# Wider first bank and relocated low-rank transpose in the last pair's projection, an earlier PSUM release between steps, and an earlier split of the LoRA B matrix

A Trainium2 kernel in raw Bass, reviewed for correctness before it was run.

## The reference

~~~python
import numpy as np
import jax
import jax.numpy as jnp
def _softmax(x, axis=-1):
    return jax.nn.softmax(x, axis=axis)
def _gelu(x):
    return jax.nn.gelu(x, approximate=True)
def _silu(x):
    return jax.nn.silu(x)
def _sigmoid(x):
    return jax.nn.sigmoid(x)
def _layernorm(x, axis=-1, eps=1e-05):
    m = jnp.mean(x, axis=axis, keepdims=True)
    v = jnp.var(x, axis=axis, keepdims=True)
    return (x - m) / jnp.sqrt(v + eps)
def _scatter_add(tgt, idx, src, axis=0):
    return tgt.at[idx].add(src)
def _segment_sum(src, seg, n):
    return jax.ops.segment_sum(src, seg, n)
kernel_name = 'mk_adaln_ffn_d1_seqx_r4_e3015e'
def setup_inputs(seed: int=0):
    np.random.seed(seed)
    _w = jnp.asarray
    def _rec_inputs():
        import jax
        import jax.numpy as jnp
        _rk = jax.random.key(seed)
        x = -7.109e-05 + 0.9999 * jax.random.normal(jax.random.fold_in(_rk, 1), (64, 64, 1024), jnp.float32)
        _lenS = 64 - jax.random.randint(jax.random.fold_in(_rk, 7), (64,), 0, max(1, 64 // 4) + 1, jnp.int32)
        _lenS2 = 64 - jax.random.randint(jax.random.fold_in(_rk, 8), (64,), 0, max(1, 64 // 4) + 1, jnp.int32)
        itok_B_0_15 = jax.random.randint(jax.random.fold_in(_rk, 11), (64,), 0, 16, jnp.int32)
        return (x, itok_B_0_15)
    x, itok_B_0_15 = _rec_inputs()
    def _L0_cond_setup():
        import jax, jax.numpy as jnp
        import numpy as np
        NUM_CONDITIONS = 16
        IN_CH = 64
        OUT_CH = 64
        B = 64
        T = 1024
        key = jax.random.key(seed)
        k_x, k_w, k_c = jax.random.split(key, 3)
        x = jax.random.normal(k_x, (B, IN_CH, T), dtype=jnp.float32)
        bound = float(np.sqrt(6.0 / IN_CH))
        weights = jax.random.uniform(k_w, (NUM_CONDITIONS, IN_CH, OUT_CH), dtype=jnp.float32, minval=-bound, maxval=bound)
        condition = jax.random.randint(k_c, (B,), 0, NUM_CONDITIONS, dtype=jnp.int64)
        return {'x': x, 'weights': weights, 'condition': condition}
    _L0_cond_all = _L0_cond_setup()
    _L0_cond_in = {k: v for k, v in _L0_cond_all.items() if k in ('weights',)}
    del _L0_cond_all
    def _L0_ffn_setup():
        import jax, jax.numpy as jnp
        import numpy as np
        B, S, D_IN, D_OUT = (2, 512, 1024, 1024)
        E, K, R = (8, 2, 16)
        SCALING = 32.0 / 16.0
        key = jax.random.key(seed)
        ks = jax.random.split(key, 6)
        x = jax.random.normal(ks[0], (B, S, D_IN), dtype=jnp.float32)
        gate_w = jax.random.normal(ks[1], (E, D_IN), dtype=jnp.float32) * 0.02
        base_w = jax.random.normal(ks[2], (D_OUT, D_IN), dtype=jnp.float32) * 0.02
        base_b = jax.random.normal(ks[3], (D_OUT,), dtype=jnp.float32) * 0.02
        lora_A = jax.random.normal(ks[4], (E, R, D_IN), dtype=jnp.float32) * 0.02
        lora_B = jax.random.normal(ks[5], (E, D_OUT, R), dtype=jnp.float32) * 0.02
        return {'x': x, 'gate_w': gate_w, 'base_w': base_w, 'base_b': base_b, 'lora_A': lora_A, 'lora_B': lora_B}
    _L0_ffn_all = _L0_ffn_setup()
    _L0_ffn_in = {k: v for k, v in _L0_ffn_all.items() if k in ('gate_w', 'base_w', 'base_b', 'lora_A', 'lora_B')}
    del _L0_ffn_all
    return {'x': x, 'itok_B_0_15': itok_B_0_15, 'L0_cond_weights': _L0_cond_in['weights'], 'L0_ffn_gate_w': _L0_ffn_in['gate_w'], 'L0_ffn_base_w': _L0_ffn_in['base_w'], 'L0_ffn_base_b': _L0_ffn_in['base_b'], 'L0_ffn_lora_A': _L0_ffn_in['lora_A'], 'L0_ffn_lora_B': _L0_ffn_in['lora_B']}
def reference(x, itok_B_0_15, L0_cond_weights, L0_ffn_gate_w, L0_ffn_base_w, L0_ffn_base_b, L0_ffn_lora_A, L0_ffn_lora_B):
    import jax
    import jax.numpy as jnp
    def _L0_cond_ref(x, weights, condition):
        import jax, jax.numpy as jnp
        import numpy as np
        NUM_CONDITIONS = 16
        IN_CH = 64
        OUT_CH = 64
        B = 64
        T = 1024
        W = weights[condition]
        return jnp.einsum('bct,bcd->bdt', x, W)
    def _L0_ffn_ref(x, gate_w, base_w, base_b, lora_A, lora_B):
        import jax, jax.numpy as jnp
        import numpy as np
        B, S, D_IN, D_OUT = (2, 512, 1024, 1024)
        E, K, R = (8, 2, 16)
        SCALING = 32.0 / 16.0
        gate_logits = jnp.einsum('bsd,ed->bse', x, gate_w)
        weights, selected = jax.lax.top_k(gate_logits, K)
        weights = jax.nn.softmax(weights.astype(jnp.float32), axis=2).astype(x.dtype)
        result = jnp.einsum('bsd,od->bso', x, base_w) + base_b
        w_full = jnp.sum(jax.nn.one_hot(selected, E, dtype=x.dtype) * weights[..., None], axis=2)
        low = jnp.einsum('bsd,erd->ebsr', x, lora_A)
        lora_out = jnp.einsum('ebsr,eor,bse->bso', low, lora_B, w_full)
        result = result + SCALING * lora_out
        return result
    x = x + _L0_ffn_ref(_L0_cond_ref(x, L0_cond_weights, itok_B_0_15), L0_ffn_gate_w, L0_ffn_base_w, L0_ffn_base_b, L0_ffn_lora_A, L0_ffn_lora_B)
    return x
_drawn_inputs = setup_inputs
def setup_inputs(seed=0):
    import zlib
    import numpy as np
    out = dict(_drawn_inputs(seed))
    spreads = {}
    factors = {'L0_ffn_base_b': 4.057}
    for name, (base, spread) in spreads.items():
        noise = np.random.default_rng([zlib.crc32(name.encode()), seed]).standard_normal(out[name].shape)
        drawn = base * np.exp(spread * noise) if base else spread * noise
        out[name] = jnp.asarray(drawn.astype(out[name].dtype))
    for name, factor in factors.items():
        out[name] = (out[name] * factor).astype(out[name].dtype)
    return out
~~~

## The kernel before

This version passed the check below.

~~~python
from contextlib import ExitStack
import concourse.bass as bass
from concourse import mybir
ALU = mybir.AluOpType
ACT = mybir.ActivationFunctionType
F32 = mybir.dt.float32
F32R = mybir.dt.float32r
I32 = mybir.dt.int32
AX_X = mybir.AxisListType.X
P = 128
TOP_K = 2
SCALING = 32.0 / 16.0
def adaln_ffn_kernel(
    nc: bass.Bass,
    x: bass.AP,
    condition: bass.AP,
    cond_w: bass.AP,
    proj_w: bass.AP,
    lora_b: bass.AP,
    base_b: bass.AP,
    out: bass.AP,
):
    B, CH, T = x.shape
    O = out.shape[2]
    ER = lora_b.shape[0]
    N = proj_w.shape[1]
    NE = N - O - ER
    RANK = ER // NE
    KT = T // P
    CONDITIONS = cond_w.shape[1] // CH
    PAIRS = B * CH // P
    HALF_K = KT // 2
    SQ = 32
    QUARTERS = P // SQ
    assert cond_w.shape[0] == P
    assert 2 * CH == P and ER == P and T == 2 * 512 and PAIRS % 4 == 0 and O == T
    BW = 384
    BANKS = [(0, BW), (BW, 2 * BW), (2 * BW, N)]
    TAIL = O - 2 * BW
    RANKS = (TAIL, TAIL + ER)
    GATES = (TAIL + ER, TAIL + ER + NE)
    assert GATES[1] <= 512 and BW + P <= 512
    x_pairs = x.rearrange("(n two) c t -> n (two c) t", two=2)
    w_blocks = proj_w.rearrange("(k p) n -> k p n", p=P)
    out_pairs = out.rearrange("(n two) c o -> n (two c) o", two=2)
    with ExitStack() as ctx:
        def sb(name, shape, dt):
            return ctx.enter_context(nc.sbuf_tensor(name, shape, dt))
        def sem(name):
            return ctx.enter_context(nc.semaphore(name))
        w_raw = sb("w_raw", [P, KT, N], F32)
        w_hi = sb("w_hi", [P, KT, N], F32R)
        w_lo = sb("w_lo", [P, KT, N], F32R)
        lb_raw = sb("lb_raw", [P, O], F32)
        lb_hi = sb("lb_hi", [P, O], F32R)
        lb_lo = sb("lb_lo", [P, O], F32R)
        bias = sb("bias", [P, O], F32)
        cw = sb("cw", [P, cond_w.shape[1]], F32)
        cw_parts = sb("cw_parts", [P, 2, cond_w.shape[1]], F32R)
        cond_sb = sb("cond_sb", [1, B], I32)
        ident = sb("ident", [P, P], F32)
        zeros = sb("zeros", [P, P], F32)
        earlier = sb("earlier", [P, NE, NE], F32)
        x_sb = sb("x_sb", [P, 4, T], F32)
        x_parts = sb("x_parts", [P, 2, 2, T], F32R)
        w_pair = sb("w_pair", [P, 2, P], F32)
        w_sel = sb("w_sel", [P, 2, 2, P], F32R)
        y_rest = w_raw[0:CH, 0:2, 0:T]
        y_sum = w_raw[0:CH, 2:4, 0:T]
        res = w_raw[:, 4:8, 0:O]
        y_moved = sb("y_moved", [P, QUARTERS, KT, SQ], F32)
        y_turned = sb("y_turned", [P, QUARTERS, KT, SQ], F32)
        y_hi = sb("y_hi", [P, 2, KT, P], F32R)
        y_lo = sb("y_lo", [P, 2, KT, P], F32R)
        logits_sb = sb("logits_sb", [P, NE], F32)
        top = sb("top", [P, 1], F32)
        below = sb("below", [P, NE], F32)
        exps = sb("exps", [P, NE], F32)
        greater = sb("greater", [P, NE, NE], F32)
        ties = sb("ties", [P, NE, NE], F32)
        rank = sb("rank", [P, NE], F32)
        chosen = sb("chosen", [P, NE], F32)
        sum_exps = sb("sum_exps", [P, 1], F32)
        scale = sb("scale", [P, 1], F32)
        gate = sb("gate", [P, NE], F32)
        low = sb("low", [P, ER], F32)
        lowT_hi = sb("lowT_hi", [P, P], F32R)
        lowT_lo = sb("lowT_lo", [P, P], F32R)
        acc = ctx.enter_context(nc.psum_tensor("acc", [P, 2, 3, 512], F32))
        mixed = ctx.enter_context(nc.psum_tensor("mixed", [P, 2, 512], F32))
        cond_in = sem("cond_in")
        cw_in = sem("cw_in")
        w_in = [sem(f"w_in{k}") for k in range(KT)]
        lb_in = sem("lb_in")
        bias_in = sem("bias_in")
        x_in = [sem(f"x_in{i}") for i in range(4)]
        stored = [sem(f"stored{i}") for i in range(4)]
        w_hi_ready = sem("w_hi_ready")
        w_ready = sem("w_ready")
        lb_hi_ready = sem("lb_hi_ready")
        lb_ready = sem("lb_ready")
        zeros_ready = sem("zeros_ready")
        w_zero = sem("w_zero")
        w_first = sem("w_first")
        first_lower = sem("first_lower")
        first_upper = sem("first_upper")
        cw_hi_ready = sem("cw_hi_ready")
        cw_ready = sem("cw_ready")
        ident_zero = sem("ident_zero")
        consts_ready = sem("consts_ready")
        mix_done = sem("mix_done")
        x_hi_ready = sem("x_hi_ready")
        x_split = sem("x_split")
        sel_ready = sem("sel_ready")
        rest_ready = sem("rest_ready")
        sum_done = sem("sum_done")
        moved = sem("moved")
        turned = sem("turned")
        y_hi_ready = sem("y_hi_ready")
        y_ready = sem("y_ready")
        proj_done = sem("proj_done")
        logits_ready = sem("logits_ready")
        top_ready = sem("top_ready")
        below_ready = sem("below_ready")
        exp_ready = sem("exp_ready")
        compared = sem("compared")
        ties_ready = sem("ties_ready")
        ahead_ready = sem("ahead_ready")
        rank_ready = sem("rank_ready")
        chosen_ready = sem("chosen_ready")
        sum_exps_ready = sem("sum_exps_ready")
        scale_ready = sem("scale_ready")
        gate_ready = sem("gate_ready")
        low_ready = sem("low_ready")
        lowT_done = sem("lowT_done")
        lowT_hi_ready = sem("lowT_hi_ready")
        lowT_ready = sem("lowT_ready")
        lora_done = sem("lora_done")
        bias_added = sem("bias_added")
        res_ready = sem("res_ready")
        def turned_half(h):
            return y_turned[:, :, h * HALF_K:(h + 1) * HALF_K, :].rearrange("p g k m -> p k g m")
        def lowT_block(c):
            return acc[:, c % 2, 0, BW:BW + P]
        block = ctx.enter_context(nc.Block())
        LOOPS = (PAIRS - 8) // 4
        LAST = PAIRS - 1
        WARM = 12
        CW_HALVES = (slice(0, CONDITIONS * CH // 2), slice(CONDITIONS * CH // 2, CONDITIONS * CH))
        @block.sync
        def _(sp):
            sp.dma_start(cond_sb[:, :], condition).then_inc(cond_in, 16)
            def load_x(j, c):
                sp.dma_start(x_sb[:, c % 4, :], x_pairs[4 * j + c]).then_inc(x_in[c % 4], 16)
            load_x(0, 0)
            for k in range(KT):
                sp.dma_start(w_raw[:, k, :], w_blocks[k]).then_inc(w_in[k], 16)
                if k == 0:
                    load_x(0, 1)
            load_x(0, 2)
            load_x(0, 3)
            sp.dma_start(lb_raw[:, :], lora_b).then_inc(lb_in, 16)
            sp.dma_start(bias[:, :], base_b.partition_broadcast(P)).then_inc(bias_in, 16)
            def store(j, c):
                sp.wait_ge(res_ready, 4 * j + c + 1)
                sp.dma_start(out_pairs[4 * j + c], res[:, c % 4, :]).then_inc(stored[c % 4], 16)
            def step(j, c):
                sp.wait_ge(bias_added, 4 * j + c)
                load_x(j, c + 3)
                store(j, c - 1)
            for n in (1, 2, 3):
                step(0, n)
            with sp.Fori(0, LOOPS) as j:
                for u in (4, 5, 6, 7):
                    step(j, u)
            step(0, PAIRS - 4)
            for n in range(PAIRS - 4, LAST):
                store(0, n)
            sp.wait_ge(res_ready, PAIRS)
            sp.dma_start(out_pairs[LAST, :, 0:BW], res[:, LAST % 4, 0:BW]).then_inc(stored[LAST % 4], 16)
            sp.dma_start(out_pairs[LAST, :, 2 * BW:O], res[:, LAST % 4, 2 * BW:O]).then_inc(stored[LAST % 4], 16)
            sp.wait_ge(res_ready, PAIRS + 1)
            sp.dma_start(out_pairs[LAST, :, BW:2 * BW], res[:, LAST % 4, BW:2 * BW]).then_inc(stored[LAST % 4], 16)
            for i in range(4):
                sp.wait_ge(stored[i], 16 * (PAIRS // 4 + (2 if i == LAST % 4 else 0)))
        @block.gpsimd
        def _(pool):
            nc.gpsimd.memset(zeros[:, :], 0.0).then_inc(zeros_ready, 1)
            nc.gpsimd.memset(w_pair[:, :, :], 0.0).then_inc(w_zero, 1)
            nc.gpsimd.memset(ident[:, :], 0.0).then_inc(ident_zero, 1)
            nc.gpsimd.memset(earlier[:, :, :], 0.0).then_inc(ident_zero, 1)
            pool.wait_ge(ident_zero, 2)
            for e in range(1, NE):
                nc.gpsimd.memset(earlier[:, e, 0:e], 1.0).then_inc(consts_ready, 1)
            nc.gpsimd.affine_select(out=ident[:, :], in_=ident[:, :], compare_op=ALU.not_equal, fill=1.0, base=0,
                                    pattern=[[-1, P]], channel_multiplier=1).then_inc(consts_ready, 1)
            def select(j, c):
                pool.wait_ge(mix_done, 8 * j + 2 * (c - 2) + 2)
                for b in range(2):
                    cond = pool.value_load(cond_sb[0:1, bass.ds(8 * j + 2 * c + b, 1)], min_val=0,
                                           max_val=CONDITIONS - 1)
                    nc.gpsimd.tensor_copy(w_sel[:, c % 2, b, :].rearrange("p (h d) -> p h d", d=CH),
                                          cw_parts[:, :, bass.ds(cond * CH, CH)]).then_inc(sel_ready, 1)
            def add_bias(j, c):
                if c >= 4:
                    pool.wait_ge(stored[c % 4], 16 * (j + c // 4))
                pool.wait_ge(mix_done, 8 * j + 2 * c + 2)
                pool.wait_ge(x_in[c % 4], 16 * (j + c // 4 + 1))
                nc.gpsimd.tensor_tensor(res[:, c % 4, :], x_sb[:, c % 4, :], bias[:, :], ALU.add) \
                    .then_inc(bias_added, 1)
            pool.wait_ge(cond_in, 16)
            lower = [pool.value_load(cond_sb[0:1, 2 * c:2 * c + 1], min_val=0, max_val=CONDITIONS - 1)
                     for c in range(2)]
            pool.wait_ge(cw_in, 16)
            pool.wait_ge(w_zero, 1)
            for c in range(2):
                nc.gpsimd.tensor_copy(w_pair[0:CH, c, 0:CH], cw[0:CH, bass.ds(lower[c] * CH, CH)]) \
                    .then_inc(first_lower, 1)
            pool.wait_ge(first_lower, 2)
            pool.wait_ge(cw_ready, 2)
            select(0, 2)
            pool.wait_ge(bias_in, 16)
            def step(j, c, ahead=True):
                pool.wait_ge(low_ready, 4 * j + c)
                add_bias(j, c - 1)
                if ahead:
                    select(j, c + 2)
            for n in (1, 2, 3, 4):
                step(0, n)
            with pool.Fori(0, LOOPS) as j:
                for u in (5, 6, 7, 8):
                    step(j, u)
            for n in range(PAIRS - 3, PAIRS):
                step(0, n, ahead=(n + 2 < PAIRS))
            add_bias(0, LAST)
        @block.scalar
        def _(act):
            act.dma_start(cw[:, :], cond_w).then_inc(cw_in, 16)
            def w_high(k):
                act.wait_ge(w_in[k], 16)
                cols = slice(0, BW if k == 0 else N)
                nc.scalar.copy(w_hi[:, k, cols], w_raw[:, k, cols]).then_inc(w_hi_ready, 1)
            def y_high_first(c, h):
                act.wait_ge(mix_done, 2 * c + h + 1)
                nc.scalar.copy(y_hi[:, c, h * HALF_K:(h + 1) * HALF_K, :],
                               mixed[:, h, :].rearrange("p (k m) -> p k m", m=P)).then_inc(y_hi_ready, 1)
            def x_high(j, c, first=False):
                act.wait_ge(x_in[c % 4], 16 * (j + c // 4 + 1))
                if not first:
                    act.wait_ge(mix_done, 8 * j + 2 * (c - 2) + 2)
                for b in range(2):
                    half = slice(b * CH, (b + 1) * CH)
                    nc.scalar.copy(x_parts[half, c % 2, b, :], x_sb[half, c % 4, :]).then_inc(x_hi_ready, 1)
            def rest(j, c, b):
                act.wait_ge(mix_done, 8 * j + 2 * c + b + 1)
                nc.scalar.copy(y_rest[:, b, :], mixed[CH:P, :, :]).then_inc(rest_ready, 1)
            def move(j, c, b, pieces):
                act.wait_ge(sum_done, 8 * j + 2 * (c - 2) + b + 1)
                for i in pieces:
                    g, q = 2 * b + i // QUARTERS, i % QUARTERS
                    piece = y_sum[i // QUARTERS * SQ:(i // QUARTERS + 1) * SQ, b, :]
                    done = nc.scalar.copy(y_moved[q * SQ:(q + 1) * SQ, g, :, :],
                                          piece.rearrange("m (k q a) -> m q k a", q=QUARTERS, a=SQ)[:, q, :, :])
                return done
            def gate_exp(j, c):
                act.wait_ge(below_ready, 4 * j + c + 1)
                nc.scalar.activation(exps[:, :], below[:, :], ACT.Exp).then_inc(exp_ready, 1)
            def lowT_high(j, c):
                act.wait_ge(lowT_done, 4 * j + c + 1)
                if c >= 1:
                    act.wait_ge(lora_done, 4 * j + c)
                nc.scalar.copy(lowT_hi[:, :], lowT_block(c)).then_inc(lowT_hi_ready, 1)
            def y_high(j, c, h):
                act.wait_ge(proj_done, 4 * j + c - 1)
                act.wait_ge(turned, 8 * j + 2 * (c - 2) + h + 1)
                high = y_hi[:, c % 2, h * HALF_K:(h + 1) * HALF_K, :].rearrange("p k (g m) -> p k g m", m=SQ)
                nc.scalar.copy(high, turned_half(h)).then_inc(y_hi_ready, 1)
            act.wait_ge(cw_in, 16)
            for cols in CW_HALVES:
                nc.scalar.copy(cw_parts[:, 0, cols], cw[:, cols]).then_inc(cw_hi_ready, 1)
            y_high_first(0, 0)
            w_high(0)
            y_high_first(0, 1)
            w_high(1)
            w_high(2)
            w_high(3)
            y_high_first(1, 0)
            w_high(4)
            y_high_first(1, 1)
            for k in range(5, KT):
                w_high(k)
            x_high(0, 2, first=True)
            x_high(0, 3, first=True)
            act.wait_ge(w_ready, 2)
            def step(j, c, ahead=True, split=True):
                if ahead:
                    rest(j, c + 1, 0)
                if c == 1:
                    act.wait_ge(lb_in, 16)
                    nc.scalar.copy(lb_hi[:, :], lb_raw[:, :]).then_inc(lb_hi_ready, 1)
                gate_exp(j, c - 1)
                if ahead:
                    if c >= 2:
                        act.wait_ge(turned, 8 * j + 2 * (c - 2) + 2)
                    move(j, c + 1, 0, range(3))
                    rest(j, c + 1, 1)
                    move(j, c + 1, 0, range(3, 8))
                lowT_high(j, c - 1)
                if ahead:
                    move(j, c + 1, 1, range(8)).then_inc(moved, 1)
                    y_high(j, c + 1, 0)
                    y_high(j, c + 1, 1)
                if split:
                    x_high(j, c + 3)
            for n in (1, 2, 3):
                step(0, n)
            with act.Fori(0, LOOPS) as j:
                for u in (4, 5, 6, 7):
                    step(j, u)
            for n in range(PAIRS - 4, PAIRS):
                step(0, n, ahead=(n + 1 < PAIRS), split=(n + 3 < PAIRS))
            gate_exp(0, LAST)
            lowT_high(0, LAST)
        @block.vector
        def _(dve):
            def w_low(k):
                dve.wait_ge(w_hi_ready, k + 1)
                nc.vector.tensor_tensor(w_lo[:, k, :], w_raw[:, k, :], w_hi[:, k, :].bitcast(F32),
                                        ALU.subtract).then_inc(w_ready, 1)
            def y_low_first(c, h):
                dve.wait_ge(y_hi_ready, 2 * c + h + 1)
                ks = slice(h * HALF_K, (h + 1) * HALF_K)
                nc.vector.tensor_tensor(y_lo[:, c, ks, :], mixed[:, h, :].rearrange("p (k m) -> p k m", m=P),
                                        y_hi[:, c, ks, :].bitcast(F32), ALU.subtract).then_inc(y_ready, 1)
            def x_low(j, c, b):
                dve.wait_ge(x_hi_ready, 8 * j + 2 * (c - 2) + b + 1)
                here, there = slice(b * CH, (b + 1) * CH), slice((1 - b) * CH, (2 - b) * CH)
                nc.vector.tensor_tensor(x_parts[there, c % 2, b, :], x_sb[here, c % 4, :],
                                        x_parts[here, c % 2, b, :].bitcast(F32), ALU.subtract).then_inc(x_split, 1)
            def add_rest(j, c, b):
                dve.wait_ge(rest_ready, 8 * j + 2 * (c - 2) + b + 1)
                if c >= 3:
                    dve.wait_ge(moved, 4 * j + c - 2)
                nc.vector.tensor_tensor(y_sum[:, b, :].rearrange("m (h t) -> m h t", h=2), mixed[0:CH, :, :],
                                        y_rest[:, b, :].rearrange("m (h t) -> m h t", h=2), ALU.add) \
                    .then_inc(sum_done, 1)
            def turn(j, c):
                dve.wait_ge(moved, 4 * j + c - 1)
                for h in range(2):
                    ks = slice(h * HALF_K, (h + 1) * HALF_K)
                    nc.vector.transpose(y_turned[:, :, ks, :], y_moved[:, :, ks, :]).then_inc(turned, 1)
            def y_low(j, c, h):
                dve.wait_ge(y_hi_ready, 8 * j + 2 * c + h + 1)
                ks = slice(h * HALF_K, (h + 1) * HALF_K)
                high = y_hi[:, c % 2, ks, :].bitcast(F32).rearrange("p k (g m) -> p k g m", m=SQ)
                low_part = y_lo[:, c % 2, ks, :].rearrange("p k (g m) -> p k g m", m=SQ)
                nc.vector.tensor_tensor(low_part, turned_half(h), high, ALU.subtract).then_inc(y_ready, 1)
            def rank_gates(j, c):
                n = 4 * j + c + 1
                logits = logits_sb[:, :]
                here = logits.unsqueeze(2).broadcast_to([P, NE, NE])
                other = logits.unsqueeze(1).broadcast_to([P, NE, NE])
                dve.wait_ge(proj_done, n)
                nc.vector.tensor_copy(logits_sb[:, :], acc[:, c % 2, 2, GATES[0]:GATES[1]]).then_inc(logits_ready, 1)
                dve.wait_ge(logits_ready, n)
                nc.vector.reduce_max(top[:, :], logits, AX_X).then_inc(top_ready, 1)
                nc.vector.tensor_tensor(ties[:, :, :], other, here, ALU.is_equal).then_inc(compared, 1)
                dve.wait_ge(top_ready, n)
                nc.vector.tensor_scalar(below[:, :], logits, top[:, :], None, ALU.subtract).then_inc(below_ready, 1)
                nc.vector.tensor_tensor(greater[:, :, :], other, here, ALU.is_gt).then_inc(compared, 1)
                dve.wait_ge(compared, 2 * n)
                nc.vector.tensor_tensor(ties[:, :, :], ties[:, :, :], earlier[:, :, :], ALU.mult) \
                    .then_inc(ties_ready, 1)
                dve.wait_ge(ties_ready, n)
                nc.vector.tensor_tensor(greater[:, :, :], greater[:, :, :], ties[:, :, :], ALU.add) \
                    .then_inc(ahead_ready, 1)
                dve.wait_ge(ahead_ready, n)
                nc.vector.reduce_sum(rank[:, :], greater[:, :, :], AX_X).then_inc(rank_ready, 1)
            def apply_gates(j, c):
                n = 4 * j + c + 1
                dve.wait_ge(rank_ready, n)
                dve.wait_ge(exp_ready, n)
                nc.vector.scalar_tensor_tensor(out=chosen[:, :], in0=rank[:, :], scalar=float(TOP_K), in1=exps[:, :],
                                               op0=ALU.is_lt, op1=ALU.mult).then_inc(chosen_ready, 1)
                dve.wait_ge(chosen_ready, n)
                nc.vector.reduce_sum(sum_exps[:, :], chosen[:, :], AX_X).then_inc(sum_exps_ready, 1)
                dve.wait_ge(sum_exps_ready, n)
                nc.vector.reciprocal(scale[:, :], sum_exps[:, :]).then_inc(scale_ready, 1)
                dve.wait_ge(scale_ready, n)
                nc.vector.tensor_scalar(gate[:, :], chosen[:, :], scale[:, :], SCALING, ALU.mult, ALU.mult) \
                    .then_inc(gate_ready, 1)
                dve.wait_ge(gate_ready, n)
                if c >= 1:
                    dve.wait_ge(lowT_done, n - 1)
                nc.vector.tensor_tensor(low[:, :].rearrange("p (e r) -> p e r", r=RANK),
                                        acc[:, c % 2, 2, RANKS[0]:RANKS[1]].rearrange("p (e r) -> p e r", r=RANK),
                                        gate[:, :].unsqueeze(2).broadcast_to([P, NE, RANK]), ALU.mult) \
                    .then_inc(low_ready, 1)
            def lowT_low(j, c):
                dve.wait_ge(lowT_hi_ready, 4 * j + c + 1)
                nc.vector.tensor_tensor(lowT_lo[:, :], lowT_block(c), lowT_hi[:, :].bitcast(F32), ALU.subtract) \
                    .then_inc(lowT_ready, 1)
            def finish(j, c):
                n = 4 * j + c + 1
                dve.wait_ge(lora_done, n)
                dve.wait_ge(bias_added, n)
                add_bank(c, slice(0, 2))
                add_bank(c, 2).then_inc(res_ready, 1)
            def add_bank(c, b):
                if type(b) is slice:
                    part = res[:, c % 4, 0:2 * BW].rearrange("p (b m) -> p b m", b=2)
                    return nc.vector.tensor_tensor(part, acc[:, c % 2, b, 0:BW], part, ALU.add)
                lo, hi = BANKS[b][0], min(BANKS[b][1], O)
                part = res[:, c % 4, lo:hi]
                return nc.vector.tensor_tensor(part, acc[:, c % 2, b, 0:hi - lo], part, ALU.add)
            dve.wait_ge(cond_in, 16)
            upper = [dve.value_load(cond_sb[0:1, 2 * c + 1:2 * c + 2], min_val=0, max_val=CONDITIONS - 1)
                     for c in range(2)]
            dve.wait_ge(cw_in, 16)
            dve.wait_ge(w_zero, 1)
            for c in range(2):
                nc.vector.tensor_copy(w_pair[CH:P, c, CH:P], cw[CH:P, bass.ds(upper[c] * CH, CH)]) \
                    .then_inc(first_upper, 1)
            for i, cols in enumerate(CW_HALVES):
                dve.wait_ge(cw_hi_ready, i + 1)
                nc.vector.tensor_tensor(cw_parts[:, 1, cols], cw[:, cols], cw_parts[:, 0, cols].bitcast(F32),
                                        ALU.subtract).then_inc(cw_ready, 1)
            dve.wait_ge(w_in[0], 16)
            nc.vector.tensor_copy(w_hi[:, 0, BW:N], w_raw[:, 0, BW:N]).then_inc(w_first, 1)
            y_low_first(0, 0)
            y_low_first(0, 1)
            dve.wait_ge(w_first, 1)
            for k in range(4):
                w_low(k)
            y_low_first(1, 0)
            w_low(4)
            y_low_first(1, 1)
            for k in range(5, KT):
                w_low(k)
            x_low(0, 2, 0)
            x_low(0, 2, 1)
            dve.wait_ge(consts_ready, NE)
            def step(j, c, ahead=True, split=True):
                rank_gates(j, c - 1)
                if ahead:
                    add_rest(j, c + 1, 0)
                apply_gates(j, c - 1)
                if ahead:
                    add_rest(j, c + 1, 1)
                if c == 1:
                    dve.wait_ge(lb_hi_ready, 1)
                    nc.vector.tensor_tensor(lb_lo[:, :], lb_raw[:, :], lb_hi[:, :].bitcast(F32), ALU.subtract) \
                        .then_inc(lb_ready, 1)
                if c == 1:
                    lowT_low(j, c - 1)
                if split:
                    x_low(j, c + 2, 0)
                if c > 1:
                    lowT_low(j, c - 1)
                if split:
                    x_low(j, c + 2, 1)
                if ahead:
                    turn(j, c + 1)
                    y_low(j, c + 1, 0)
                finish(j, c - 1)
                if ahead:
                    y_low(j, c + 1, 1)
            for n in (1, 2, 3):
                step(0, n)
            with dve.Fori(0, LOOPS) as j:
                for u in (4, 5, 6, 7):
                    step(j, u)
            for n in range(PAIRS - 4, PAIRS):
                step(0, n, ahead=(n + 1 < PAIRS), split=(n + 2 < PAIRS))
            rank_gates(0, LAST)
            apply_gates(0, LAST)
            lowT_low(0, LAST)
            dve.wait_ge(lora_done, PAIRS)
            dve.wait_ge(bias_added, PAIRS)
            add_bank(LAST, 2)
            add_bank(LAST, 0).then_inc(res_ready, 1)
            dve.wait_ge(lora_done, PAIRS + 1)
            add_bank(LAST, 1).then_inc(res_ready, 1)
        @block.tensor
        def _(pe):
            PRODUCTS = [(y_hi, w_hi), (y_hi, w_lo), (y_lo, w_hi)]
            def project(c, k, b, product, last=2):
                y_part, w_part = PRODUCTS[product]
                lo, hi = BANKS[b]
                return nc.tensor.matmul(acc[:, c % 2, b, 0:hi - lo], y_part[:, c % 2, k, :], w_part[:, k, lo:hi],
                                        start=(k == 0 and product == 0), stop=(k == KT - 1 and product == last))
            def mix_first(c, h):
                x_blocks = x_sb[:, c, :].rearrange("p (k m) -> p k m", m=P)
                for k in range(HALF_K):
                    last = nc.tensor.matmul(mixed[:, h, k * P:(k + 1) * P], x_blocks[:, h * HALF_K + k, :],
                                            w_pair[:, c, :], start=True, stop=True)
                last.then_inc(mix_done, 1)
            def mix(j, c, b):
                n2 = 8 * j + 2 * (c - 2)
                pe.wait_ge(x_split, n2 + b + 1)
                pe.wait_ge(sel_ready, n2 + b + 1)
                if b == 1 or c >= 3:
                    pe.wait_ge(sum_done, n2 + b)
                if b == 0 and c == 2:
                    pe.wait_ge(y_ready, 4)
                for h in range(2):
                    last = nc.tensor.matmul(mixed[:, h, :], w_sel[:, c % 2, b, :],
                                            x_parts[:, c % 2, b, h * 512:(h + 1) * 512], start=True, stop=True)
                last.then_inc(mix_done, 1)
            def transpose_low(j, c):
                pe.wait_ge(low_ready, 4 * j + c + 1)
                nc.tensor.matmul(lowT_block(c), low[:, :], ident[:, :], start=False, stop=True, is_transpose=True,
                                 skip_group_check=True).then_inc(lowT_done, 1)
            def experts(c, b):
                lo, hi = BANKS[b][0], min(BANKS[b][1], O)
                for low_part, lb_part in ((lowT_hi, lb_hi), (lowT_hi, lb_lo), (lowT_lo, lb_hi)):
                    last = nc.tensor.matmul(acc[:, c % 2, b, 0:hi - lo], low_part[:, :], lb_part[:, lo:hi],
                                            start=False, stop=(low_part is lowT_lo), skip_group_check=True)
                return last
            def first_step():
                def with_w_lo(k):
                    pe.wait_ge(w_ready, k + 1)
                    for b in range(3):
                        done = project(0, k, b, 1, last=1)
                    return done
                for k in range(KT):
                    if k % HALF_K == 0:
                        pe.wait_ge(y_hi_ready, k // HALF_K + 1)
                    pe.wait_ge(w_hi_ready, k + 1)
                    for b in range(3):
                        if k == 0 and b == 1:
                            pe.wait_ge(w_first, 1)
                        project(0, k, b, 0, last=1)
                    if k % HALF_K == 0:
                        pe.wait_ge(y_ready, k // HALF_K + 1)
                    for b in range(3):
                        project(0, k, b, 2, last=1)
                    if k == 0:
                        pe.wait_ge(x_in[1], 16)
                        pe.wait_ge(first_lower, 2)
                        pe.wait_ge(first_upper, 2)
                        mix_first(1, 0)
                        pe.wait_ge(y_ready, 2)
                        mix_first(1, 1)
                        with_w_lo(0)
                    if k >= 2:
                        with_w_lo(k - 1)
                with_w_lo(KT - 1).then_inc(proj_done, 1)
            def step(j, c, ahead=True):
                s = 4 * j + c
                if ahead and c >= 2:
                    mix(j, c + 1, 0)
                if c >= 2:
                    pe.wait_ge(res_ready, s - 1)
                for k in range(KT):
                    if k % HALF_K == 0:
                        pe.wait_ge(y_ready, 2 * s + k // HALF_K + 1)
                    for product in range(3):
                        for b in range(3):
                            done = project(c, k, b, product)
                    if k == 0 and c == 1:
                        mix(j, c + 1, 0)
                    if k == (2 if c == 1 else 1) and ahead:
                        mix(j, c + 1, 1)
                    if k == 3:
                        transpose_low(j, c - 1)
                    if k == 5:
                        if c == 1:
                            pe.wait_ge(lb_ready, 1)
                        pe.wait_ge(lowT_ready, s)
                        for b in range(3):
                            last = experts(c - 1, b)
                        last.then_inc(lora_done, 1)
                done.then_inc(proj_done, 1)
            def last_step(c):
                pe.wait_ge(res_ready, c - 1)
                pe.wait_ge(y_ready, 2 * c + 2)
                for b in (2, 0, 1):
                    for k in range(KT):
                        for product in range(3):
                            done = project(c, k, b, product)
                        if b == 2 and k == 5:
                            transpose_low(0, c - 1)
                        if b == 1 and k == 0:
                            transpose_low(0, c)
                        if b == 1 and k == 4:
                            pe.wait_ge(lowT_ready, c + 1)
                            experts(c, 2)
                            experts(c, 0).then_inc(lora_done, 1)
                    if b == 2:
                        done.then_inc(proj_done, 1)
                        pe.wait_ge(lowT_ready, c)
                        for before in range(3):
                            last = experts(c - 1, before)
                        last.then_inc(lora_done, 1)
                    if b == 1:
                        experts(c, 1).then_inc(lora_done, 1)
            pe.wait_ge(zeros_ready, 1)
            for _ in range(WARM):
                nc.tensor.matmul(acc[:, 1, 0, 0:P], zeros[:, :], zeros[:, :], start=True, stop=True)
            pe.wait_ge(x_in[0], 16)
            pe.wait_ge(first_lower, 1)
            pe.wait_ge(first_upper, 1)
            mix_first(0, 0)
            mix_first(0, 1)
            pe.wait_ge(consts_ready, NE)
            first_step()
            for n in (1, 2, 3):
                step(0, n)
            with pe.Fori(0, LOOPS) as j:
                for u in (4, 5, 6, 7):
                    step(j, u)
            for n in range(PAIRS - 4, LAST):
                step(0, n)
            last_step(LAST)
def kernel(**inputs):
    import numpy as np
    import concourse.bacc as bacc
    from concourse.bass_utils import run_bass_kernel_spmd
    x = np.ascontiguousarray(inputs["x"])
    lora_a = np.asarray(inputs["L0_ffn_lora_A"])
    E, R, T = lora_a.shape
    base_w = np.asarray(inputs["L0_ffn_base_w"])
    cond_w = np.asarray(inputs["L0_cond_weights"])
    cond_cols = cond_w.transpose(1, 0, 2).reshape(cond_w.shape[1], -1)
    arrays = {
        "x": x,
        "condition": np.ascontiguousarray(inputs["itok_B_0_15"]).reshape(1, -1),
        "cond_w": np.ascontiguousarray(np.concatenate([cond_cols, cond_cols])),
        "proj_w": np.ascontiguousarray(np.concatenate(
            [base_w, lora_a.reshape(E * R, T), np.asarray(inputs["L0_ffn_gate_w"])]).T),
        "lora_b": np.ascontiguousarray(np.asarray(inputs["L0_ffn_lora_B"]).transpose(0, 2, 1)).reshape(E * R, -1),
        "base_b": np.ascontiguousarray(inputs["L0_ffn_base_b"]),
    }
    nc = bacc.Bacc("TRN2", target_bir_lowering=False, num_devices=1)
    args = [nc.dram_tensor(f"in_{name}", a.shape, mybir.dt.from_np(a.dtype), kind="ExternalInput").ap()
            for name, a in arrays.items()]
    shape = (x.shape[0], x.shape[1], base_w.shape[0])
    out = nc.dram_tensor("out", shape, mybir.dt.float32, kind="ExternalOutput").ap()
    adaln_ffn_kernel(nc, *args, out)
    r = run_bass_kernel_spmd(nc, [{f"in_{name}": a for name, a in arrays.items()}], core_ids=[0])
    return r.results[0]["out"]
~~~

## The change

The change shortens the end of the kernel and the hand-over between steps. In the last pair the output columns are cut 512/256/256, so less work remains in the final bank. The transposed low-rank block for that pair moves to the `mixed` buffer, which is idle by then, and is transposed earlier. In ordinary steps the tensor engine may refill banks 0 and 1 as soon as `banks_added` says they were drained, and waits for `res_ready` only before bank 2. The rounding copy of `lb_raw` moves ahead of the steady-state steps.

~~~diff
--- before.py
+++ after.py
@@ -38,8 +38,9 @@
     BANKS = [(0, BW), (BW, 2 * BW), (2 * BW, N)]
     TAIL = O - 2 * BW
     RANKS = (TAIL, TAIL + ER)
     GATES = (TAIL + ER, TAIL + ER + NE)
+    LAST_BANKS = [(0, 512), (512, 2 * BW), (2 * BW, N)]
     assert GATES[1] <= 512 and BW + P <= 512
     x_pairs = x.rearrange("(n two) c t -> n (two c) t", two=2)
     w_blocks = proj_w.rearrange("(k p) n -> k p n", p=P)
     out_pairs = out.rearrange("(n two) c o -> n (two c) o", two=2)
@@ -136,13 +137,14 @@
         lowT_hi_ready = sem("lowT_hi_ready")
         lowT_ready = sem("lowT_ready")
         lora_done = sem("lora_done")
         bias_added = sem("bias_added")
+        banks_added = sem("banks_added")
         res_ready = sem("res_ready")
         def turned_half(h):
             return y_turned[:, :, h * HALF_K:(h + 1) * HALF_K, :].rearrange("p g k m -> p k g m")
         def lowT_block(c):
-            return acc[:, c % 2, 0, BW:BW + P]
+            return mixed[:, 0, 0:P] if c == PAIRS - 1 else acc[:, c % 2, 0, BW:BW + P]
         block = ctx.enter_context(nc.Block())
         LOOPS = (PAIRS - 8) // 4
         LAST = PAIRS - 1
         WARM = 12
@@ -176,12 +178,13 @@
             step(0, PAIRS - 4)
             for n in range(PAIRS - 4, LAST):
                 store(0, n)
             sp.wait_ge(res_ready, PAIRS)
-            sp.dma_start(out_pairs[LAST, :, 0:BW], res[:, LAST % 4, 0:BW]).then_inc(stored[LAST % 4], 16)
-            sp.dma_start(out_pairs[LAST, :, 2 * BW:O], res[:, LAST % 4, 2 * BW:O]).then_inc(stored[LAST % 4], 16)
-            sp.wait_ge(res_ready, PAIRS + 1)
-            sp.dma_start(out_pairs[LAST, :, BW:2 * BW], res[:, LAST % 4, BW:2 * BW]).then_inc(stored[LAST % 4], 16)
+            for b in (0, 2, 1):
+                lo, hi = LAST_BANKS[b][0], min(LAST_BANKS[b][1], O)
+                if b == 1:
+                    sp.wait_ge(res_ready, PAIRS + 1)
+                sp.dma_start(out_pairs[LAST, :, lo:hi], res[:, LAST % 4, lo:hi]).then_inc(stored[LAST % 4], 16)
             for i in range(4):
                 sp.wait_ge(stored[i], 16 * (PAIRS // 4 + (2 if i == LAST % 4 else 0)))
         @block.gpsimd
         def _(pool):
@@ -290,15 +293,14 @@
             for k in range(5, KT):
                 w_high(k)
             x_high(0, 2, first=True)
             x_high(0, 3, first=True)
+            act.wait_ge(lb_in, 16)
+            nc.scalar.copy(lb_hi[:, :], lb_raw[:, :]).then_inc(lb_hi_ready, 1)
             act.wait_ge(w_ready, 2)
             def step(j, c, ahead=True, split=True):
                 if ahead:
                     rest(j, c + 1, 0)
-                if c == 1:
-                    act.wait_ge(lb_in, 16)
-                    nc.scalar.copy(lb_hi[:, :], lb_raw[:, :]).then_inc(lb_hi_ready, 1)
                 gate_exp(j, c - 1)
                 if ahead:
                     if c >= 2:
                         act.wait_ge(turned, 8 * j + 2 * (c - 2) + 2)
@@ -403,15 +405,15 @@
             def finish(j, c):
                 n = 4 * j + c + 1
                 dve.wait_ge(lora_done, n)
                 dve.wait_ge(bias_added, n)
-                add_bank(c, slice(0, 2))
+                add_bank(c, slice(0, 2)).then_inc(banks_added, 1)
                 add_bank(c, 2).then_inc(res_ready, 1)
-            def add_bank(c, b):
+            def add_bank(c, b, banks=BANKS):
                 if type(b) is slice:
                     part = res[:, c % 4, 0:2 * BW].rearrange("p (b m) -> p b m", b=2)
                     return nc.vector.tensor_tensor(part, acc[:, c % 2, b, 0:BW], part, ALU.add)
-                lo, hi = BANKS[b][0], min(BANKS[b][1], O)
+                lo, hi = banks[b][0], min(banks[b][1], O)
                 part = res[:, c % 4, lo:hi]
                 return nc.vector.tensor_tensor(part, acc[:, c % 2, b, 0:hi - lo], part, ALU.add)
             dve.wait_ge(cond_in, 16)
             upper = [dve.value_load(cond_sb[0:1, 2 * c + 1:2 * c + 2], min_val=0, max_val=CONDITIONS - 1)
@@ -476,18 +478,18 @@
             apply_gates(0, LAST)
             lowT_low(0, LAST)
             dve.wait_ge(lora_done, PAIRS)
             dve.wait_ge(bias_added, PAIRS)
-            add_bank(LAST, 2)
-            add_bank(LAST, 0).then_inc(res_ready, 1)
+            add_bank(LAST, 2, LAST_BANKS)
+            add_bank(LAST, 0, LAST_BANKS).then_inc(res_ready, 1)
             dve.wait_ge(lora_done, PAIRS + 1)
-            add_bank(LAST, 1).then_inc(res_ready, 1)
+            add_bank(LAST, 1, LAST_BANKS).then_inc(res_ready, 1)
         @block.tensor
         def _(pe):
             PRODUCTS = [(y_hi, w_hi), (y_hi, w_lo), (y_lo, w_hi)]
-            def project(c, k, b, product, last=2):
+            def project(c, k, b, product, last=2, banks=BANKS):
                 y_part, w_part = PRODUCTS[product]
-                lo, hi = BANKS[b]
+                lo, hi = banks[b]
                 return nc.tensor.matmul(acc[:, c % 2, b, 0:hi - lo], y_part[:, c % 2, k, :], w_part[:, k, lo:hi],
                                         start=(k == 0 and product == 0), stop=(k == KT - 1 and product == last))
             def mix_first(c, h):
                 x_blocks = x_sb[:, c, :].rearrange("p (k m) -> p k m", m=P)
@@ -510,10 +512,10 @@
             def transpose_low(j, c):
                 pe.wait_ge(low_ready, 4 * j + c + 1)
                 nc.tensor.matmul(lowT_block(c), low[:, :], ident[:, :], start=False, stop=True, is_transpose=True,
                                  skip_group_check=True).then_inc(lowT_done, 1)
-            def experts(c, b):
-                lo, hi = BANKS[b][0], min(BANKS[b][1], O)
+            def experts(c, b, banks=BANKS):
+                lo, hi = banks[b][0], min(banks[b][1], O)
                 for low_part, lb_part in ((lowT_hi, lb_hi), (lowT_hi, lb_lo), (lowT_lo, lb_hi)):
                     last = nc.tensor.matmul(acc[:, c % 2, b, 0:hi - lo], low_part[:, :], lb_part[:, lo:hi],
                                             start=False, stop=(low_part is lowT_lo), skip_group_check=True)
                 return last
@@ -550,14 +552,16 @@
                 s = 4 * j + c
                 if ahead and c >= 2:
                     mix(j, c + 1, 0)
                 if c >= 2:
-                    pe.wait_ge(res_ready, s - 1)
+                    pe.wait_ge(banks_added, s - 1)
                 for k in range(KT):
                     if k % HALF_K == 0:
                         pe.wait_ge(y_ready, 2 * s + k // HALF_K + 1)
                     for product in range(3):
                         for b in range(3):
+                            if k == 0 and product == 0 and b == 2 and c >= 2:
+                                pe.wait_ge(res_ready, s - 1)
                             done = project(c, k, b, product)
                     if k == 0 and c == 1:
                         mix(j, c + 1, 0)
                     if k == (2 if c == 1 else 1) and ahead:
@@ -577,25 +581,25 @@
                 pe.wait_ge(y_ready, 2 * c + 2)
                 for b in (2, 0, 1):
                     for k in range(KT):
                         for product in range(3):
-                            done = project(c, k, b, product)
+                            done = project(c, k, b, product, banks=LAST_BANKS)
                         if b == 2 and k == 5:
                             transpose_low(0, c - 1)
-                        if b == 1 and k == 0:
+                        if b == 0 and k == 6:
                             transpose_low(0, c)
-                        if b == 1 and k == 4:
+                        if b == 1 and k == 1:
                             pe.wait_ge(lowT_ready, c + 1)
-                            experts(c, 2)
-                            experts(c, 0).then_inc(lora_done, 1)
+                            experts(c, 2, LAST_BANKS)
+                            experts(c, 0, LAST_BANKS).then_inc(lora_done, 1)
                     if b == 2:
                         done.then_inc(proj_done, 1)
                         pe.wait_ge(lowT_ready, c)
                         for before in range(3):
                             last = experts(c - 1, before)
                         last.then_inc(lora_done, 1)
                     if b == 1:
-                        experts(c, 1).then_inc(lora_done, 1)
+                        experts(c, 1, LAST_BANKS).then_inc(lora_done, 1)
             pe.wait_ge(zeros_ready, 1)
             for _ in range(WARM):
                 nc.tensor.matmul(acc[:, 1, 0, 0:P], zeros[:, :], zeros[:, :], start=True, stop=True)
             pe.wait_ge(x_in[0], 16)
~~~

## The check

The check is the build for the chip, then a run in the instruction-level simulator with its race detector on. The run must end, and the outputs must be finite and agree with the reference within bounds. The ways it can end:

A. it passes
B. a data race: two accesses to the same memory (SBUF, PSUM or DRAM) that nothing orders, a PSUM bank conflict among them
C. a semaphore race: a wait that different increments can meet, or an increment or clear that is not ordered with a wait and can change what the wait sees
D. deadlock or hang: instructions wait on each other for ever, whether the build finds the cycle, the simulator stops, or the run times out
E. NaN or inf turns up in an output or on the way
F. wrong values: finite, but they differ from the reference by more than the check allows
G. a read of memory that was never written or still holds another tile's data, or an access out of bounds
H. the build refuses the kernel: no space, an operand or instruction that the hardware rules do not allow, or a check of the builder such as low-precision accumulation
I. the chip stops the program with an error

## The review, before the run

Sizes: PAIRS = 32, LAST = 31, N = 1160. `acc` fills six banks and `mixed` two.

**Last transpose into `mixed` (least trusted).** `lowT_block(31)` is now `mixed[:, 0, 0:P]`, but `transpose_low` still issues `start=False, stop=True, is_transpose=True`.

At the old address this was sound. `acc[:, c % 2, 0, BW:BW + P]` lies in a bank whose bits were cleared by that pair's `project` with `start=True`. Columns 384–511 had not been written since, so the transpose overwrote them. `start=False` also protected the open sums in columns 0–383.

The new address has a different history. The last writer of `mixed[:, 0, :]` is `mix(0, 31, 1)` in step 30, with `start=True, stop=True` over all 512 columns and 128 partitions. Every written-bit there is therefore set, and nothing clears them. Reads by ScalarE and VectorE leave them alone.

The Trainium skill's "PSUM — Partial Sum Buffer" says a write without the start flag adds where the bit is set. It exempts only 1- and 2-byte transposes from adding. `low` and `ident` are F32, so this one should add.

`lowT_hi` and `lowT_lo` would then hold low^T plus the old mix. Partitions 0–63 hold the main product, with standard deviation about sqrt(64)·0.177 = 1.4. Partitions 64–127 hold only the small remainder. Through `lora_b` (0.02) the error is about 8·1.4·0.02 = 0.23 per output of pair 31, against outputs of size about 1.4. It is finite and confined to the last two batch rows. `skip_group_check=True` silences any complaint of the group check.

**Ordering on `mixed`: safe.** `add_rest(31, 1)` waits for `rest_ready`. VectorE later raises `y_ready` to 64 and `low_ready` to 32. PE waits for both before the transpose, so no reader is still in flight.

**`banks_added`: safe.** Only `finish` raises it, once for each of pairs 0–30. Step s waits for s−1, meaning pair s−2 has left banks 0 and 1 of the same half. `lowT_low` and the ScalarE copy of that pair precede `lora_done`, hence `finish`. Bank 2 is guarded by `pe.wait_ge(res_ready, s - 1)` before its first matmul. PE may write banks 0 and 1 while VectorE reads bank 2, but these are different banks.

**Deadlock: none found.** Step s−1 issues the experts of pair s−2, so `lora_done` reaches s−1 before step s needs `banks_added`. In `last_step`, bank 2 gives `proj_done` 32 and the experts of pair 30 give `lora_done` 31. `finish(30)` and the gates of 31 follow, giving `low_ready` 32 for the transpose at b = 0, k = 6. `lowT_ready` 32 then releases the experts at b = 1, k = 1. `lora_done` ends at 33, matching `PAIRS + 1`.

**Last banks: safe.** Widths are 512, 256 and 392; none exceeds a bank. `project`, `experts`, `add_bank` and the stores for pair 31 all use `LAST_BANKS`, while `experts(c - 1, before)` correctly keeps `BANKS`. Bank 0 now has no spare columns, and nothing else is placed there for pair 31.

**Stores: safe.** Columns 0:512 and 768:1024 go after `res_ready` 32, and 512:768 after 33. `stored[3]` gets 7 + 3 = 10 completions, equal to 8 + 2.

**`lb_hi`: safe.** The `lb_in` DMA depends on nothing, there is one increment of `lb_hi_ready`, and VectorE still waits for it in step 1. `act.wait_ge(w_ready, 2)` still precedes the first overwrite of `w_raw`.

**Uninitialised reads and shapes: safe.** All of `mixed[:, 0, 0:P]` is written before it is read, and the 128×128 shapes agree.

The remaining doubt is whether the simulator treats an fp32 transpose as always overwriting; then the kernel passes.

Chances: A 22%, B 4%, C 1%, D 2%, E 1%, F 67%, G 1%, H 2%, I 0%.

Forecast: F.

## The result

The version gave wrong values.

~~~text
output 0 (64, 64, 1024): relative error 3.004e-02 (under 2e-2 is asked for); farthest at (62, 45, 781): 0.03487497568130493 for 1.1991901397705078
~~~

## Why

**The fault.** Two lines no longer agree. The changed helper reads `return mixed[:, 0, 0:P] if c == PAIRS - 1 else acc[:, c % 2, 0, BW:BW + P]`. The unchanged transpose still writes that block with `start=False, stop=True, is_transpose=True`.

At the old address `start=False` was correct. The pair's first `project` matmul on bank 0 has `start=True`, which clears the written-bits of the whole 2 KiB bank. Columns 384 to 511 were not written afterwards, so the transpose found clear bits and overwrote.

`mixed[:, 0, 0:P]` has another history:

1. In step 30, `mix(0, 31, 1)` writes `mixed[:, h, :]` over all 512 columns and 128 partitions with `start=True`. Every bit of the bank is left set.
2. ScalarE copies rows 64 to 127 out (`rest`), and VectorE adds rows 0 to 63 (`add_rest`). Neither changes a bit.
3. In `last_step`, `transpose_low(0, c)` with c = 31 writes 128 columns there without the start flag. `low` and `ident` are F32. The bits are set, so the old values stay in the sum.
4. `lowT_high` and `lowT_low` split low^T plus the old mix into `lowT_hi` and `lowT_lo`, and `experts(31, ...)` multiplies both parts by `lora_b`.

**The numbers.** Rows 0 to 63 of the old block hold batch 63's mixed signal at times 0 to 127. Its deviation is about 8 · 0.177 = 1.41. Rows 64 to 127 hold only the small remainder. The error per output of pair 31 is about sqrt(64) · 1.41 · 0.02 = 0.226.

If the reported relative error is a root-sum-square ratio, which the message does not say, the size fits. Pair 31 is 1 of 32 pairs and the outputs have a size of about 1.36. So 3.004e-2 · sqrt(32) · 1.36 = 0.231 within that pair.

The farthest place, (62, 45, 781), lies in pair 31 (batches 62 and 63). Its error is about 1.16, or five deviations. That is plausible for the largest of 131,072 values.

**Lines not involved.** Column 781 lies in bank 2, which is `(2 * BW, N)` in both `BANKS` and `LAST_BANKS`, so the new column cut does not explain it. The cut is only why the block had to leave bank 0, which is now full at 512 columns. The counts of `banks_added` and the move of the `lb_hi` copy were traced and fit, and they would not single out pair 31.

**Repair.** None is shown. The smallest is to let only this transpose start afresh: `start=(c == LAST)` in `transpose_low` (not run). It clears the bits of that `mixed` bank, where no sum is open, and overwrites. By the same rule this would be a cure, because the stale addend disappears.

`start=True` for every pair would be wrong. In `acc` bank 0 it would clear the bits under that pair's projected sums in columns 0 to 383, and the first `experts` matmul on that bank would overwrite those sums instead of adding to them.

**Not settled.** Only the worst place is printed, so the restriction to batches 62 and 63 is inferred from the code. No run isolates the transpose from the other edits.

## On a chip

Very likely yes: the last two batches would come out wrong with no error raised. This rests on the Trainium skill's "PSUM — Partial Sum Buffer", which says a write without the start flag adds where the bit is set and exempts only 1- and 2-byte transposes; no chip run is shown.

## The review in hindsight

The review forecast F and named the cause. The deciding step was to ask who last wrote the new address: "Every written-bit there is therefore set, and nothing clears them." It set this against the old address, where the bank had just been cleared and the columns were untouched.

It then checked the operand type, since a 2-byte transpose would have overwritten. Its estimate of 0.23 per output of pair 31 agrees with about 0.231 inferred from the message, if that figure is a root-sum-square ratio. The printed worst place is in batch 62, one of the two it pointed to.

Its stated doubt was whether the simulator treats an fp32 transpose as always overwriting. The failure speaks against that, though no run tested it alone. No real flaw stands out. It could have gone one step further and said that the stale block is batch 63's signal, so batch 62 receives values of its neighbour.

## What to carry to other kernels

When a matmul or fp32 transpose without the start flag is moved to another PSUM address, find the last TensorE write to the new columns and the last start that cleared their bank. A flag that overwrote in a freshly cleared bank adds in one that was fully written, even after every reader has finished. Ordering through semaphores does not clear the bits, and `skip_group_check=True`, by its name, takes away a check, so the bit history must be traced by hand.
